# A change to a kernel

A Trainium2 kernel in Tile for eight cores. Each change is traced through the code before it is run; then its result is given, and at the end why.

## The inputs

From the reference program:

~~~python
kernel_name = 'mk_flamingo_gated_d1_seqx_r2_437b8b'
~~~

The reference program's inputs, by name, type and shape, before any split over the cores:

~~~text
x: bfloat16 [8, 1024, 512]
ctx_768: bfloat16 [8, 1024, 384]
g_xattn: bfloat16 [1]
g_ffn: bfloat16 [1]
L0_xattn_Wq: bfloat16 [512, 512]
L0_xattn_Wk: bfloat16 [384, 512]
L0_xattn_Wv: bfloat16 [384, 512]
L0_xattn_Wo: bfloat16 [512, 512]
L0_xattn_bo: bfloat16 [512]
L0_ffn_Wq: bfloat16 [512, 512]
L0_ffn_bq: bfloat16 [512]
L0_ffn_Wk: bfloat16 [512, 512]
L0_ffn_bk: bfloat16 [512]
L0_ffn_Wv: bfloat16 [512, 512]
L0_ffn_bv: bfloat16 [512]
L0_ffn_Wp: bfloat16 [512, 512]
L0_ffn_bp: bfloat16 [512]
L0_ffn_Wr: bfloat16 [15, 512]
L0_ffn_br: bfloat16 [15]
L0_ffn_Ws: bfloat16 [2, 512]
L0_ffn_bs: bfloat16 [2]
L0_ffn_temperature: bfloat16 [16, 1, 1]
L0_ffn_query_embedding: bfloat16 [16, 1, 32]
~~~

## The kernel

This version passes the check below. Parts that the changes do not touch are left out, as marked.

~~~python
from concourse import bass, mybir
from concourse.masks import make_identity
BF = mybir.dt.bfloat16
F32 = mybir.dt.float32
I32 = mybir.dt.int32
AF = mybir.ActivationFunctionType
ALU = mybir.AluOpType
AX = mybir.AxisListType
GROUPS = [list(range(8))]
LN_EPS = 1e-5
F_SHIFT = -28.0
R_LO = 1e-30
R_HI = 1e25
def input_shard_spec():
    allc = ("core_a", "core_b", "hbm")
    return {"x": (allc, None, None), "ctx_768": (allc, None, None)}
def exact_path(tc, ins, out):
    nc = tc.nc
    V, S, T, G, SP = nc.vector, nc.scalar, nc.tensor, nc.gpsimd, nc.sync
    gd = nc.dram_tensor("gath_exact", [8, 128, 4096], BF)
    def bcast(ap, p=128):
        return ap.unsqueeze(0).to_broadcast([p] + list(ap.shape))
    with tc.sbuf_pool(name="ec", bufs=1) as ec, tc.sbuf_pool(name="ew", bufs=2) as ew, \
            tc.psum_pool(name="es", bufs=2) as es, tc.psum_pool(name="et", bufs=1) as et, \
            tc.psum_pool(name="em", bufs=2) as em:
        def load(nm, shape, src, tag=None):
            t = ec.tile(shape, BF, name=nm, tag=tag or nm)
            SP.dma_start(out=t[:], in_=src)
            return t
        def load_w(nm, a):
            return load("e_" + nm, [128, a, 512], ins[nm][:, :].rearrange("(a p) o -> p a o", p=128), tag=f"wl{a}")
        def load_b(nm, ap, n):
            return load("e_" + nm, [128, n], bcast(ap))
        x_sb = load("e_x", [128, 8, 512], ins["x"][0].rearrange("(t p) d -> p t d", p=128))
        c_sb = load("e_c", [128, 8, 384], ins["ctx_768"][0].rearrange("(t p) d -> p t d", p=128))
        ident = ec.tile([128, 128], BF, name="e_id")
        make_identity(nc, ident[:])
        nhalf = ec.tile([128, 16], F32, name="e_nh")
        V.memset(nhalf[:], -0.5)
        g2 = ec.tile([128, 2], BF, name="e_g2")
        SP.dma_start(out=g2[:, 0:1], in_=bcast(ins["g_xattn"][:]))
        SP.dma_start(out=g2[:, 1:2], in_=bcast(ins["g_ffn"][:]))
        tg = ec.tile([128, 2], F32, name="e_tg")
# ... lines 44 to 48 left out
        sp = ec.tile([128, 16], F32, name="e_sp")
# ... lines 50 to 54 left out
        def tpose(dst, srcs, p=128):
            pt = et.tile([128, 8, 128], BF, name="e_tp")
            for i, s in enumerate(srcs):
                T.transpose(pt[:, i, 0:p], s, ident[0:p, 0:p])
            V.tensor_copy(dst, pt[:, 0:len(srcs), 0:p])
        def rows_T(dst, src, n):
            for t in range(8):
                tpose(dst[:, :, t * 128:(t + 1) * 128], [src[:, t, i * 128:(i + 1) * 128] for i in range(n)])
        def norm_T(dst, src):
            for t in range(8):
                st = ew.tile([128, 6], F32, name="e_st")
                mv = ew.tile([128, 2], F32, name="e_mv")
                V.bn_stats(st[:], src[:, t, :])
                V.bn_aggr(mv[:], st[:])
                rs = ew.tile([128, 1], F32, name="e_rs")
                G.tensor_scalar(rs[:], mv[:, 1:2], 1.0, LN_EPS, op0=ALU.mult, op1=ALU.add)
                G.tensor_tensor(rs[:], rs[:], nhalf[:, 0:1], op=ALU.pow)
                xn = ew.tile([128, 512], BF, name="e_xn")
                V.tensor_scalar(xn[:], src[:, t, :], mv[:, 0:1], rs[:], op0=ALU.subtract, op1=ALU.mult)
                tpose(dst[:, :, t * 128:(t + 1) * 128], [xn[:, i * 128:(i + 1) * 128] for i in range(4)])
        def cols(dst, w, n, src):
            for ct in range(4):
                for c in range(2):
                    p = em.tile([128, 512], F32, name="e_pj")
                    for i in range(n):
                        T.matmul(p[:], w[:, i, ct * 128:(ct + 1) * 128], src[:, i, c * 512:(c + 1) * 512],
                                 start=i == 0, stop=i == n - 1)
                    V.tensor_copy(dst[:, ct, c * 512:(c + 1) * 512], p[:])
        def rows(src, w, n, evac):
            for t in range(8):
                p = em.tile([128, 512], F32, name="e_pj")
                for i in range(n):
                    T.matmul(p[:], src[:, i, t * 128:(t + 1) * 128], w[:, i, :], start=i == 0, stop=i == n - 1)
                evac(t, p)
        def attend(dst, qT, kT, v, nh, hd, scale):
            for t in range(8):
                for h in range(nh):
                    r0, ct = (h * hd) % 128, (h * hd) // 128
                    s = es.tile([128, 1024], F32, name="e_s")
                    for c in range(2):
                        T.matmul(s[:, c * 512:(c + 1) * 512], qT[r0:r0 + hd, ct, t * 128:(t + 1) * 128],
                                 kT[r0:r0 + hd, ct, c * 512:(c + 1) * 512], start=True, stop=True)
                    nb = ew.tile([128, 1], F32, name="e_nb")
                    V.tensor_reduce(nb[:], s[:], axis=AX.X, op=ALU.max)
                    V.tensor_scalar(nb[:], nb[:], -scale, None, op0=ALU.mult)
                    p = ew.tile([128, 1024], BF, name="e_p")
                    sm = ew.tile([128, 1], F32, name="e_sm")
                    S.activation(p[:], s[:], AF.Exp, bias=nb[:], scale=scale, accum_out=sm[:])
                    V.reciprocal(sm[:], sm[:])
                    pT = ew.tile([128, 8, 128], BF, name="e_pT")
                    tpose(pT[:], [p[:, k * 128:(k + 1) * 128] for k in range(8)])
                    o = em.tile([128, 512], F32, name="e_pj")
                    for k in range(8):
                        T.matmul(o[:, 0:hd], pT[:, k, :], v[:, k, h * hd:(h + 1) * hd], start=k == 0, stop=k == 7)
                    V.tensor_scalar(dst[:, t, h * hd:(h + 1) * hd], o[:, 0:hd], sm[:], None, op0=ALU.mult)
        cT = ec.tile([128, 3, 1024], BF, name="e_cT")
        xT = ec.tile([128, 4, 1024], BF, name="e_xT")
        qT = ec.tile([128, 4, 1024], BF, name="e_qT")
        kT = ec.tile([128, 4, 1024], BF, name="e_kT")
        v = ec.tile([128, 8, 512], BF, name="e_v")
        o = ec.tile([128, 8, 512], BF, name="e_o")
        x2 = ec.tile([128, 8, 512], F32, name="e_x2")
        rows_T(cT, c_sb, 3)
        norm_T(xT, x_sb)
        cols(qT, load_w("L0_xattn_Wq", 4), 4, xT)
        cols(kT, load_w("L0_xattn_Wk", 3), 3, cT)
        rows(cT, load_w("L0_xattn_Wv", 3), 3, lambda t, p: V.tensor_copy(v[:, t, :], p[:]))
        attend(o, qT, kT, v, 8, 64, 64 ** -0.5)
        rows_T(xT, o, 4)
        bo = load_b("L0_xattn_bo", ins["L0_xattn_bo"][:], 512)
        def add_x(t, p):
            V.tensor_tensor(x2[:, t, :], p[:], bo[:], op=ALU.add)
            V.scalar_tensor_tensor(x2[:, t, :], x2[:, t, :], tg[:, 0:1], x_sb[:, t, :], op0=ALU.mult, op1=ALU.add)
        rows(xT, load_w("L0_xattn_Wo", 4), 4, add_x)
        norm_T(xT, x2)
        def load_wT(nm):
            w = load_w(nm, 4)
            wT = ec.tile([128, 4, 512], BF, name="e_wT", tag="wT")
            for it in range(4):
                tpose(wT[:, it, :].rearrange("p (a o) -> p a o", a=4), [w[:, a, it * 128:(it + 1) * 128] for a in range(4)])
            return wT
        bias = {n: load_b(f"L0_ffn_{n}", ins[f"L0_ffn_{n}"][:], 512) for n in ("bq", "bk", "bv", "bp")}
        qe = load_b("L0_ffn_query_embedding", ins["L0_ffn_query_embedding"][:, 0, :].flatten(), 512)
        def heads(ap):
            return ap.rearrange("p (h d) -> p h d", d=32)
        def q_row(t, p):
            q = ew.tile([128, 512], F32, name="e_q")
            V.tensor_tensor(q[:], p[:], bias["bq"][:], op=ALU.add)
            sq = ew.tile([128, 512], F32, name="e_sq")
            V.tensor_tensor(sq[:], q[:], q[:], op=ALU.mult)
            n = ew.tile([128, 16], F32, name="e_n")
            V.tensor_reduce(n[:], heads(sq[:]), axis=AX.X, op=ALU.add)
            G.tensor_tensor(n[:], n[:], nhalf[:], op=ALU.pow)
            V.tensor_tensor(heads(q[:]), heads(q[:]), n[:].unsqueeze(2).to_broadcast([128, 16, 32]), op=ALU.mult)
            V.tensor_tensor(o[:, t, :], q[:], qe[:], op=ALU.add)
        rows(xT, load_wT("L0_ffn_Wq"), 4, q_row)
        rows_T(qT, o, 4)
        def k_row(t, p):
            q = ew.tile([128, 512], F32, name="e_q")
            V.tensor_tensor(q[:], p[:], bias["bk"][:], op=ALU.add)
            V.tensor_tensor(heads(o[:, t, :]), heads(q[:]), sp[:].unsqueeze(2).to_broadcast([128, 16, 32]), op=ALU.mult)
        rows(xT, load_wT("L0_ffn_Wk"), 4, k_row)
        rows_T(kT, o, 4)
        rows(xT, load_wT("L0_ffn_Wv"), 4, lambda t, p: V.tensor_tensor(v[:, t, :], p[:], bias["bv"][:], op=ALU.add))
        attend(o, qT, kT, v, 16, 32, 1.0)
        rows_T(xT, o, 4)
        wrs = ec.tile([17, 512], BF, name="e_wrs")
        SP.dma_start(out=wrs[0:15, :], in_=ins["L0_ffn_Wr"][:, :])
        SP.dma_start(out=wrs[15:17, :], in_=ins["L0_ffn_Ws"][:, :])
        brs = ec.tile([128, 17], BF, name="e_brs")
        SP.dma_start(out=brs[:, 0:15], in_=bcast(ins["L0_ffn_br"][:]))
        SP.dma_start(out=brs[:, 15:17], in_=bcast(ins["L0_ffn_bs"][:]))
        wrsT = ec.tile([128, 4, 17], BF, name="e_wrsT")
        tpose(wrsT[:], [wrs[:, i * 128:(i + 1) * 128] for i in range(4)], 17)
        g = ec.tile([128, 8], F32, name="e_g")
        def gate(t, p):
            l = ew.tile([128, 17], F32, name="e_l")
            V.tensor_tensor(l[:], p[:, 0:17], brs[:], op=ALU.add)
            m8 = ew.tile([128, 8], F32, name="e_m8")
            V.max(m8[:], l[:, 0:15])
            m2 = ew.tile([128, 1], F32, name="e_m2")
            V.tensor_reduce(m2[:], l[:, 15:17], axis=AX.X, op=ALU.max)
            e = ew.tile([128, 20], F32, name="e_e")
            V.tensor_scalar(e[:, 0:15], l[:, 0:15], m8[:, 0:1], None, op0=ALU.subtract)
            V.tensor_scalar(e[:, 15:18], m8[:, 0:3], m8[:, 0:1], None, op0=ALU.subtract)
            V.tensor_scalar(e[:, 18:20], l[:, 15:17], m2[:], None, op0=ALU.subtract)
            S.activation(e[:], e[:], AF.Exp)
            sm = ew.tile([128, 3], F32, name="e_s3")
# ... lines 183 to 186 left out
            sw = ew.tile([128, 2], F32, name="e_sw")
            V.tensor_scalar(sw[:], e[:, 18:20], sm[:, 1:2], None, op0=ALU.mult)
            a = ew.tile([128, 2], F32, name="e_a")
            V.tensor_tensor(a[:, 0:1], sm[:, 2:3], sm[:, 0:1], op=ALU.mult)
            V.scalar_tensor_tensor(a[:, 0:1], a[:, 0:1], 3.0, sw[:, 1:2], op0=ALU.mult, op1=ALU.mult)
            V.tensor_reduce(a[:, 1:2], sw[:], axis=AX.X, op=ALU.add)
            V.scalar_tensor_tensor(a[:, 0:1], a[:, 1:2], sw[:, 0:1], a[:, 0:1], op0=ALU.mult, op1=ALU.add)
            V.tensor_scalar(g[:, t:t + 1], a[:, 0:1], 2.0, None, op0=ALU.mult)
        for t in range(8):
            p = em.tile([128, 512], F32, name="e_pj")
# ... lines 197 to 199 left out
        def fin(t, p):
            q = ew.tile([128, 512], F32, name="e_q")
            V.scalar_tensor_tensor(q[:], p[:], g[:, t:t + 1], bias["bp"][:], op0=ALU.mult, op1=ALU.add)
            V.scalar_tensor_tensor(o[:, t, :], q[:], tg[:, 1:2], x2[:, t, :], op0=ALU.mult, op1=ALU.add)
# ... lines 204 to 212 left out
def kernel(tc, ins, outs):
    nc = tc.nc
    out = outs[0]
    with tc.sbuf_pool(name="fl", bufs=1) as fl:
        bad = main_path(tc, ins, out, fl)
    with tc.If(bad != 0):
        exact_path(tc, ins, out)
def main_path(tc, ins, out, fl):
    nc = tc.nc
    V, S, T, G, SP = nc.vector, nc.scalar, nc.tensor, nc.gpsimd, nc.sync
    x_d = ins["x"][0]
    c_d = ins["ctx_768"][0]
    from contextlib import ExitStack
    with ExitStack() as es:
        cst = es.enter_context(tc.sbuf_pool(name="cst", bufs=1))
        wk = es.enter_context(tc.sbuf_pool(name="wk", bufs=2))
        pp = es.enter_context(tc.sbuf_pool(name="pp", bufs=10))
        ps = es.enter_context(tc.psum_pool(name="ps", bufs=1))
        ring = {"s": [0, 2], "ax": [6, 4], "af": [4], "mm": [7, 5]}
        turn = {"s": 0, "ax": 0, "af": 0, "mm": 0}
        def bank(kind, shape, dt):
            r = ring[kind]
            b = r[turn[kind] % len(r)]
            turn[kind] += 1
            n = "x".join(str(v) for v in shape[1:]) + ("b" if dt == BF else "")
            nm = f"{kind}{b}_{n}"
            return ps.tile(shape, dt, name=nm, tag=nm, offset=b * 2048)
        x_sb = cst.tile([128, 8, 512], BF, name="x_sb", tag="G0")
        x2 = cst.tile([128, 8, 512], F32, name="x2")
        c_sb = cst.tile([128, 8, 384], BF, name="c_sb", tag="A")
        cT = cst.tile([128, 3, 1024], BF, name="cT", tag="Y")
        xnT = cst.tile([128, 4, 1024], BF, name="xnT", tag="G1")
        wq = cst.tile([128, 4, 512], BF, name="wq", tag="B")
        wkk = cst.tile([128, 3, 512], BF, name="wkk")
        wv = cst.tile([128, 3, 512], BF, name="wv")
        wo = cst.tile([128, 4, 512], BF, name="wo")
        qT = cst.tile([128, 4, 1024], BF, name="qT", tag="G2")
        kT = cst.tile([128, 4, 1024], BF, name="kT", tag="G3")
        vx = cst.tile([128, 8, 8, 66], BF, name="vx")
        fkT = cst.tile([128, 4, 1024], BF, name="fkT")
        vf = cst.tile([128, 8, 16, 34], BF, name="vf")
        wT = [cst.tile([128, 4, 512], BF, name=f"wT{i}") for i in range(4)]
        wrsT = cst.tile([128, 4, 17], BF, name="wrsT")
        wrs = cst.tile([17, 512], BF, name="wrs")
        ident = cst.tile([128, 128], BF, name="ident")
        ones = cst.tile([128, 128], BF, name="ones")
        bo_b = cst.tile([128, 512], BF, name="bo_b")
        bq_b = cst.tile([128, 512], BF, name="bq_b")
        bv_b = cst.tile([128, 512], BF, name="bv_b")
        bp_b = cst.tile([128, 512], BF, name="bp_b")
        qe_b = cst.tile([128, 512], BF, name="qe_b")
        brs_b = cst.tile([128, 17], BF, name="brs_b")
        bk_c = cst.tile([128, 4], BF, name="bk_c")
        bk_f = cst.tile([128, 4], F32, name="bk_f")
        tm_r = cst.tile([128, 16], BF, name="tm_r")
        spk = cst.tile([128, 4], F32, name="spk")
        sp1 = cst.tile([128, 16], F32, name="sp1")
        bps = cst.tile([128, 512], F32, name="bps")
        bos = cst.tile([128, 512], F32, name="bos")
        g2 = cst.tile([128, 2], BF, name="g2")
        tg = cst.tile([128, 2], F32, name="tg")
        nhalf = cst.tile([128, 4], F32, name="nhalf")
        rr = cst.tile([128, 192], F32, name="rr")
        rx = rr[:, 0:64].rearrange("p (c a q h) -> p c a q h", c=4, a=4, q=2)
        rf = rr[:, 64:192].rearrange("p (c a q h) -> p c a q h", c=4, a=4, q=2)
        def bcast(ap, p=128):
            return ap.unsqueeze(0).to_broadcast([p] + list(ap.shape))
        SP.dma_start(out=x_sb[:, 0, :], in_=x_d[0:128, :])
        S.dma_start(out=x_sb[:, 1, :], in_=x_d[128:256, :])
        SP.dma_start(out=tm_r[:], in_=bcast(ins["L0_ffn_temperature"][:, 0, 0]))
        S.dma_start(out=c_sb[:, 0:2, :], in_=c_d[0:256, :].rearrange("(t p) c -> p t c", p=128))
        SP.dma_start(out=g2[:, 0:1], in_=bcast(ins["g_xattn"][:]))
        SP.dma_start(out=g2[:, 1:2], in_=bcast(ins["g_ffn"][:]))
        SP.dma_start(out=c_sb[:, 2:4, :], in_=c_d[256:512, :].rearrange("(t p) c -> p t c", p=128))
        S.dma_start(out=wkk[:], in_=ins["L0_xattn_Wk"][:, :].rearrange("(a p) o -> p a o", p=128))
        SP.dma_start(out=wq[:], in_=ins["L0_xattn_Wq"][:, :].rearrange("(a p) o -> p a o", p=128))
        SP.dma_start(out=c_sb[:, 4:8, :], in_=c_d[512:1024, :].rearrange("(t p) c -> p t c", p=128))
        SP.dma_start(out=wv[:], in_=ins["L0_xattn_Wv"][:, :].rearrange("(a p) o -> p a o", p=128))
        SP.dma_start(out=x_sb[:, 2:4, :], in_=x_d[256:512, :].rearrange("(t p) c -> p t c", p=128))
        SP.dma_start(out=x_sb[:, 4:8, :], in_=x_d[512:1024, :].rearrange("(t p) c -> p t c", p=128))
        wraw = []
        def load_raw(nm):
            w = wk.tile([128, 4, 512], BF, name="wraw", bufs=2)
            SP.dma_start(out=w[:], in_=ins[nm][:, :].rearrange("(a p) i -> p a i", p=128))
            wraw.append(w)
        load_raw("L0_ffn_Wk")
        load_raw("L0_ffn_Wq")
        SP.dma_start(out=wo[:], in_=ins["L0_xattn_Wo"][:, :].rearrange("(a p) o -> p a o", p=128))
        SP.dma_start(out=bo_b[:], in_=bcast(ins["L0_xattn_bo"][:]))
        with nc.allow_non_contiguous_dma(reason="tiny per-partition parameters"):
            SP.dma_start(out=bk_c[:], in_=ins["L0_ffn_bk"][:].rearrange("(t p) -> p t", p=128))
        SP.dma_start(out=bp_b[:], in_=bcast(ins["L0_ffn_bp"][:]))
        SP.dma_start(out=bq_b[:], in_=bcast(ins["L0_ffn_bq"][:]))
        SP.dma_start(out=qe_b[:], in_=bcast(ins["L0_ffn_query_embedding"][:, 0, :].flatten()))
        SP.dma_start(out=bv_b[:], in_=bcast(ins["L0_ffn_bv"][:]))
        SP.dma_start(out=wrs[0:15, :], in_=ins["L0_ffn_Wr"][:, :])
        SP.dma_start(out=wrs[15:17, :], in_=ins["L0_ffn_Ws"][:, :])
        SP.dma_start(out=brs_b[:, 0:15], in_=bcast(ins["L0_ffn_br"][:]))
        SP.dma_start(out=brs_b[:, 15:17], in_=bcast(ins["L0_ffn_bs"][:]))
        load_raw("L0_ffn_Wv")
        load_raw("L0_ffn_Wp")
        make_identity(nc, ident[:])
        V.memset(nhalf[:], -0.5)
        V.memset(ones[:], 1.0)
        G.memset(vx[:, :, :, 64:65], 1.0)
        G.memset(vf[:, :, :, 32:33], 1.0)
        def transpose4(dst, srcs, eng=None):
            n = len(srcs)
            p = bank("mm", [128, 4, 128], BF)
            for i, s in enumerate(srcs):
                T.transpose(p[:, i, :], s, ident[:])
            if eng is S:
                S.copy(dst, p[:, 0:n, :])
            else:
                V.tensor_copy(dst, p[:, 0:n, :])
        xn = {}
        def ln_a(src, c, i, key):
            if i == 0:
                xn[(key, c)] = (wk.tile([128, 2, 2], F32, name="mv", bufs=4), wk.tile([128, 2], F32, name="rs", bufs=4))
            mv, rs = xn[(key, c)]
            st = wk.tile([128, 6], F32, name="st", bufs=4)
            V.bn_stats(st[:], src[:, 2 * c + i, :])
            V.bn_aggr(mv[:, i, :], st[:])
            if i == 1:
                G.tensor_scalar(rs[:], mv[:, :, 1], 1.0, LN_EPS, op0=ALU.mult, op1=ALU.add)
                G.tensor_tensor(rs[:], rs[:], nhalf[:, 0:2], op=ALU.pow)
        def ln_b(src, c, key):
            mv, rs = xn.pop((key, c))
            for i in range(2):
                v = wk.tile([128, 512], BF, name="xn", bufs=4)
                V.tensor_scalar(v[:], src[:, 2 * c + i, :], mv[:, i, 0:1], rs[:, i:i + 1], op0=ALU.subtract, op1=ALU.mult)
                xn[(key, c, i)] = v
        def ln_c(dst, c, i, key, eng=None):
            v = xn.pop((key, c, i))
            t = 2 * c + i
            transpose4(dst[:, :, t * 128:(t + 1) * 128], [v[:, k * 128:(k + 1) * 128] for k in range(4)], eng)
        def x_lna(c):
            ln_a(x_sb, c, 0, "x")
            ln_a(x_sb, c, 1, "x")
        def x_lnb(c):
            ln_b(x_sb, c, "x")
        def x_lnc(c, i, eng=None):
            ln_c(xnT, c, i, "x", eng)
        def x_res(t):
            G.tensor_tensor(x2[:, t, :], x_sb[:, t, :], bos[:], op=ALU.add)
        def ctx_tile(t, eng=None):
            transpose4(cT[:, :, t * 128:(t + 1) * 128], [c_sb[:, t, i * 128:(i + 1) * 128] for i in range(3)], eng)
        def x_q(ct0, n, c, eng=None):
            p = bank("mm", [128, 2, 256], F32)
            for j in range(n):
                ct = ct0 + j
                for i in range(4):
                    T.matmul(p[:, j, :], wq[:, i, ct * 128:(ct + 1) * 128], xnT[:, i, c * 256:(c + 1) * 256],
                             start=i == 0, stop=i == 3, skip_group_check=True)
            (S.copy if eng is S else V.tensor_copy)(qT[:, ct0:ct0 + n, c * 256:(c + 1) * 256], p[:, 0:n, :])
        def x_k(ct, c, eng=None):
            p = bank("mm", [128, 512], F32)
            for i in range(3):
                T.matmul(p[:], wkk[:, i, ct * 128:(ct + 1) * 128], cT[:, i, c * 512:(c + 1) * 512],
                         start=i == 0, stop=i == 2)
            (S.copy if eng is S else V.tensor_copy)(kT[:, ct, c * 512:(c + 1) * 512], p[:])
        def x_v(t, eng=None):
            p = bank("mm", [128, 512], F32)
            for i in range(3):
                T.matmul(p[:], cT[:, i, t * 128:(t + 1) * 128], wv[:, i, :], start=i == 0, stop=i == 2)
            (S.copy if eng is S else V.tensor_copy)(vx[:, t, :, 0:64], p[:].rearrange("p (h d) -> p h d", d=64))
        def w_transpose(wi, it, eng=None):
            transpose4(wT[wi][:, it, :].rearrange("p (a o) -> p a o", a=4),
                       [wraw[(0, 2, 1, 3)[wi]][:, ot, it * 128:(it + 1) * 128] for ot in range(4)], eng)
        def wrs_transpose():
            p = bank("mm", [128, 4, 18], BF)
            for i in range(4):
                T.transpose(p[:, i, 0:17], wrs[:, i * 128:(i + 1) * 128], ident[0:17, 0:17])
            V.tensor_copy(wrsT[:], p[:, :, 0:17])
        P = {}
        acc = {}
        osb = {}
        late = {}
        def x_s(c, pr, kp):
            s = bank("s", [128, 2, 2, 256], F32)
            for k in range(2):
                for j in range(2):
                    kt = 2 * kp + k
                    T.matmul(s[:, j, k, :], kT[64 * j:64 * j + 64, pr, kt * 128:(kt + 1) * 128],
                             qT[64 * j:64 * j + 64, pr, c * 256:(c + 1) * 256],
                             start=True, stop=True, skip_group_check=True)
            p = pp.tile([128, 2, 2, 256], BF, name="p")
            S.activation(p[:], s[:], AF.Exp, scale=64 ** -0.5)
            P[("x", c, pr, kp)] = p
        def x_av(c, pr, kp):
            p = P.pop(("x", c, pr, kp))
            if kp == 0:
                acc["x"] = bank("ax", [128, 2, 2, 65], F32)
                if pr == 0:
                    osb[("x", c)] = wk.tile([128, 2, 512], BF, name="osx")
            a = acc["x"]
            for k in range(2):
                for j in range(2):
                    for q in range(2):
                        T.matmul(a[:, q, j, :], p[:, j, k, q * 128:(q + 1) * 128], vx[:, 2 * kp + k, 2 * pr + j, 0:65],
                                 start=kp == 0 and k == 0 and j == 0 and q == 0, stop=kp == 3 and k == 1,
                                 skip_group_check=True)
            if kp == 3:
                r = rx[:, c, pr]
                V.reciprocal(r, a[:, :, :, 64])
                V.tensor_tensor(osb[("x", c)][:, :, pr * 128:(pr + 1) * 128].rearrange("p q (h d) -> p q h d", d=64),
                                a[:, :, :, 0:64], r.unsqueeze(3).to_broadcast([128, 2, 2, 64]), op=ALU.mult)
        def f_s(c, Q, kp, us):
            ss = {u: bank("s", [128, 2, 2, 256], F32) for u in us}
            for k in range(2):
                for u in us:
                    for h in range(2):
                        j, kt = 2 * u + h, 2 * kp + k
                        T.matmul(ss[u][:, h, k, :], fkT[32 * j:32 * j + 32, Q, kt * 128:(kt + 1) * 128],
                                 late["fqT"][32 * j:32 * j + 32, Q, c * 256:(c + 1) * 256],
                                 start=True, stop=True, skip_group_check=True, tile_position=(32 * j, 0))
            for u in us:
                p = pp.tile([128, 2, 2, 256], BF, name="p")
                S.activation(p[:], ss[u][:], AF.Exp, bias=F_SHIFT)
                P[("f", c, Q, kp, u)] = p
        def f_av(c, Q, kp, u):
            split = c < 2
            p = P.pop(("f", c, Q, kp, u))
            first, last = split or kp == 0, split or kp == 3
            if first and u == 0:
                acc["f"] = bank("af", [128, 2, 4, 33], F32)
                if Q == 0 and kp == 0:
                    osb[("f", c)] = wk.tile([128, 2, 512], BF, name="osf")
                    if c == 0:
                        late["part"] = cst.tile([128, 2, 4, 264], F32, name="part", tag="B")
            a = acc["f"]
            for k in range(2):
                for j in range(2):
                    for q in range(2):
                        T.matmul(a[:, q, 2 * u + j, :], p[:, j, k, q * 128:(q + 1) * 128],
                                 vf[:, 2 * kp + k, 4 * Q + 2 * u + j, 0:33],
                                 start=first and u == 0 and k == 0 and j == 0 and q == 0,
                                 stop=last and k == 1, skip_group_check=True)
            if last and u == 1:
                src = a[:]
                if split:
                    pv = late["part"][:, c, Q].rearrange("p (q h d) -> p q h d", q=2, h=4)
                    if kp == 0:
                        V.tensor_copy(pv, a[:])
                    else:
                        V.tensor_tensor(pv, pv, a[:], op=ALU.add)
                    src = pv
                if kp == 3:
                    r = rf[:, c, Q]
                    V.reciprocal(r, src[:, :, :, 32])
                    V.tensor_tensor(osb[("f", c)][:, :, Q * 128:(Q + 1) * 128].rearrange("p q (h d) -> p q h d", d=32),
                                    src[:, :, :, 0:32], r.unsqueeze(3).to_broadcast([128, 2, 4, 32]), op=ALU.mult)
        oT = {}
        def xp1(t, eng=None):
            o = osb[("x", t // 2)]
            oT[t] = wk.tile([128, 4, 128], BF, name="oT", bufs=3)
            transpose4(oT[t][:], [o[:, t % 2, i * 128:(i + 1) * 128] for i in range(4)], eng)
        def xp2(t):
            p = bank("mm", [128, 512], F32)
            o = oT.pop(t)
            for i in range(4):
                T.matmul(p[:], o[:, i, :], wo[:, i, :], start=i == 0, stop=i == 3)
            V.scalar_tensor_tensor(x2[:, t, :], p[:], tg[:, 0:1], x2[:, t, :], op0=ALU.mult, op1=ALU.add)
            ln_a(x2, t // 2, t % 2, "y")
        def y_lnb(c):
            ln_b(x2, c, "y")
        def xp3(t, eng=None):
            if t == 0:
                late["ynT"] = cst.tile([128, 4, 1024], BF, name="ynT", tag="Y")
            ln_c(late["ynT"], t // 2, t % 2, "y", eng)
        def x_bp(t):
            G.tensor_tensor(x2[:, t, :], x2[:, t, :], bps[:], op=ALU.add)
        def f_k(cp, c):
            p = bank("mm", [128, 2, 256], F32)
            for j in range(2):
                ct = 2 * cp + j
                for i in range(4):
                    T.matmul(p[:, j, :], wT[0][:, i, ct * 128:(ct + 1) * 128], late["ynT"][:, i, c * 256:(c + 1) * 256],
                             start=i == 0, stop=i == 3, skip_group_check=True)
            for j in range(2):
                ct = 2 * cp + j
                V.tensor_scalar(fkT[:, ct, c * 256:(c + 1) * 256], p[:, j, :], bk_f[:, ct:ct + 1], spk[:, ct:ct + 1],
                                op0=ALU.add, op1=ALU.mult)
        def f_v(t):
            p = bank("mm", [128, 512], F32)
            for i in range(4):
                T.matmul(p[:], late["ynT"][:, i, t * 128:(t + 1) * 128], wT[1][:, i, :], start=i == 0, stop=i == 3)
            V.tensor_tensor(vf[:, t, :, 0:32], p[:].rearrange("p (h d) -> p h d", d=32),
                            bv_b[:].rearrange("p (h d) -> p h d", d=32), op=ALU.add)
        qrow = {}
        def f_q1(t):
            c, i = t // 2, t % 2
            if i == 0:
                qrow[c] = [wk.tile([128, 2, 512], F32, name="qr", bufs=1), wk.tile([128, 32], F32, name="qs")]
            qr, qs = qrow[c]
            p = bank("mm", [128, 512], F32)
            for k in range(4):
                T.matmul(p[:], late["ynT"][:, k, t * 128:(t + 1) * 128], wT[2][:, k, :], start=k == 0, stop=k == 3)
            V.tensor_tensor(qr[:, i, :], p[:], bq_b[:], op=ALU.add)
            sq = wk.tile([128, 512], F32, name="sq", bufs=3)
            G.tensor_tensor(sq[:], qr[:, i, :], qr[:, i, :], op=ALU.mult)
            qrow[(c, i, "sq")] = sq
        def f_q1b(t):
            c, i = t // 2, t % 2
            qs, sq = qrow[c][1], qrow.pop((c, i, "sq"))
            V.tensor_reduce(qs[:, i * 16:(i + 1) * 16], sq[:].rearrange("p (h d) -> p h d", d=32), axis=AX.X, op=ALU.add)
        def f_q2(c):
            qr, a = qrow[c]
            y = wk.tile([128, 32], F32, name="qy")
            u = wk.tile([128, 32], F32, name="qu")
            h = wk.tile([128, 32], F32, name="qh")
            V.tensor_scalar(u[:].bitcast(I32), a[:].bitcast(I32), 1, None, op0=ALU.logical_shift_right)
            V.tensor_scalar(y[:].bitcast(I32), u[:].bitcast(I32), -1.0, float(0x5F3759DF), op0=ALU.mult, op1=ALU.add)
            V.tensor_scalar(h[:], a[:], -0.5, None, op0=ALU.mult)
            for _ in range(3):
                V.tensor_tensor(u[:], y[:], y[:], op=ALU.mult)
                V.tensor_tensor(u[:], u[:], h[:], op=ALU.mult)
                V.scalar_tensor_tensor(y[:], u[:], 1.5, y[:], op0=ALU.add, op1=ALU.mult)
            for i in range(2):
                m = wk.tile([128, 512], F32, name="sq", bufs=3)
                G.tensor_tensor(m[:].rearrange("p (h d) -> p h d", d=32), qr[:, i, :].rearrange("p (h d) -> p h d", d=32),
                                y[:, i * 16:(i + 1) * 16].unsqueeze(2).to_broadcast([128, 16, 32]), op=ALU.mult)
                qb = wk.tile([128, 512], BF, name="qb", bufs=4)
                G.tensor_tensor(qb[:], m[:], qe_b[:], op=ALU.add)
                qrow[(c, i)] = qb
        def f_q3(t, eng=None):
            qb = qrow.pop((t // 2, t % 2))
            if t == 0:
                late["fqT"] = cst.tile([128, 4, 1024], BF, name="fqT", tag="A")
            transpose4(late["fqT"][:, :, t * 128:(t + 1) * 128], [qb[:, k * 128:(k + 1) * 128] for k in range(4)], eng)
        hT = {}
        def fp0(c, Q):
            if Q == 0:
                hT[c] = wk.tile([128, 2, 4, 128], BF, name="hT")
            p = bank("mm", [128, 4, 128], BF)
            for i in range(2):
                T.transpose(p[:, i, :], osb[("f", c)][:, i, Q * 128:(Q + 1) * 128], ident[:])
            V.tensor_copy(hT[c][:, :, Q, :], p[:, 0:2, :])
        gt = {}
        def fp1(c):
            lg = bank("mm", [128, 2, 17], F32)
            for i in range(2):
                for k in range(4):
                    T.matmul(lg[:, i, :], hT[c][:, i, k, :], wrsT[:, k, :], start=i == 0 and k == 0, stop=k == 3,
                             skip_group_check=True)
            n = 2
            ls = wk.tile([128, n, 17], F32, name="ls")
            V.tensor_tensor(ls[:], lg[:], brs_b[:].unsqueeze(1).to_broadcast([128, n, 17]), op=ALU.add)
            e = wk.tile([128, n, 20], F32, name="e")
            m8 = wk.tile([128, n, 8], F32, name="m8")
            m2 = wk.tile([128, n], F32, name="m2")
# ... lines 564 to 570 left out
        def fp1e(c):
            S.activation(gt[c][:], gt[c][:], AF.Exp)
        def fp2(c):
            n = 2
            e = gt[c]
            sm = wk.tile([128, n, 3], F32, name="sm")
# ... lines 577 to 579 left out
            rc = wk.tile([128, n, 2], F32, name="rc")
            V.reciprocal(rc[:], sm[:, :, 0:2])
            sw = wk.tile([128, n, 2], F32, name="sw")
            V.tensor_tensor(sw[:], e[:, :, 18:20], rc[:, :, 1:2].to_broadcast([128, n, 2]), op=ALU.mult)
            g = wk.tile([128, n], F32, name="g")
            gs = wk.tile([128, n], F32, name="gs")
# ... lines 586 to 592 left out
            gt[("res", c)] = wk.tile([128, 2, 512], BF, name="res")
        def fp3(c, i):
            p = bank("mm", [128, 512], F32)
            for k in range(4):
                T.matmul(p[:], hT[c][:, i, k, :], wT[3][:, k, :], start=k == 0, stop=k == 3)
            V.scalar_tensor_tensor(gt[("res", c)][:, i, :], p[:], gt[c][:, i:i + 1], x2[:, 2 * c + i, :],
                                   op0=ALU.mult, op1=ALU.add)
        def send(c, i):
            t = 2 * c + i
            gd = cst.tile([128, 8, 512], BF, name=f"gd{t}", tag=f"G{t % 4}")
            with tc.collective(replica_groups=GROUPS, shared_outs=[gd[:]], sems=1) as cc:
                (recv,) = cc.sems
                inc = cc.remote_dma_broadcast_einops(gd[:], gt[("res", c)][:, i, :], remote_sem=recv,
                                                     repeat="R p f -> S p R f")
                cc.wait_inc(recv, inc, acquire=[gd[:]])
            SP.dma_start(out=out[:, t * 128:(t + 1) * 128, :].rearrange("r p d -> p r d"), in_=gd[:])
        cnt = fl.tile([128, 3], F32, name="cnt")
        cntb = fl.tile([128, 1], BF, name="cntb")
        okm = fl.tile([128, 192], F32, name="okm")
        flag = fl.tile([128, 1], I32, name="flag")
        flags = fl.tile([128, 8, 1], I32, name="flags")
        fsum = fl.tile([128, 1], I32, name="fsum")
        def in_range(lo, hi, k):
            V.tensor_scalar(okm[:, lo:hi], rr[:, lo:hi], R_LO, None, op0=ALU.is_ge)
            V.scalar_tensor_tensor(okm[:, lo:hi], rr[:, lo:hi], R_HI, okm[:, lo:hi], op0=ALU.is_le, op1=ALU.mult)
            V.tensor_reduce(cnt[:, k:k + 1], okm[:, lo:hi], axis=AX.X, op=ALU.add)
        def share_flag():
            V.tensor_tensor(cntb[:], cnt[:, 0:1], cnt[:, 1:2], op=ALU.add)
            p = bank("mm", [128, 1], F32)
            T.matmul(p[:], ones[:], cntb[:], start=True, stop=True)
            V.tensor_scalar(flag[:], p[:], float(128 * 192) - 0.5, None, op0=ALU.is_lt)
            with tc.collective(replica_groups=GROUPS, shared_outs=[flags[:]], sems=1) as cc:
                (recv,) = cc.sems
                inc = cc.remote_dma_broadcast_einops(flags[:], flag[:], remote_sem=recv, repeat="R p f -> S p R f")
                cc.wait_inc(recv, inc, acquire=[flags[:]])
            V.tensor_reduce(fsum[:], flags[:, :, 0], axis=AX.X, op=ALU.max)
        def params():
            V.scalar_tensor_tensor(sp1[:], tm_r[:], -1.0, tm_r[:], op0=ALU.mult, op1=ALU.min)
            S.activation(sp1[:], sp1[:], AF.Exp)
            S.activation(sp1[:], sp1[:], AF.Ln, bias=1.0)
            S.activation(tg[:], g2[:], AF.Exp, scale=2.0)
        def params2():
            V.scalar_tensor_tensor(sp1[:], tm_r[:], 0.0, sp1[:], op0=ALU.max, op1=ALU.add)
            for g in range(4):
                V.tensor_scalar(spk[32 * g:32 * g + 32, :],
                                sp1[32 * g:32 * g + 32, :].rearrange("p (t g) -> p t g", g=4)[:, :, g],
                                32.0 ** -0.5, None, op0=ALU.mult)
            V.tensor_copy(bk_f[:], bk_c[:])
            V.tensor_scalar(tg[:], tg[:], 1.0, None, op0=ALU.add)
            V.reciprocal(tg[:], tg[:])
            V.tensor_scalar(tg[:], tg[:], -2.0, 1.0, op0=ALU.mult, op1=ALU.add)
        def scaled_biases():
            V.tensor_scalar(bos[:], bo_b[:], tg[:, 0:1], None, op0=ALU.mult)
            V.tensor_scalar(bps[:], bp_b[:], tg[:, 1:2], None, op0=ALU.mult)
        xs = [(c, pr, kp) for c in range(4) for pr in range(4) for kp in range(4)]
        fu = [(c, Q, kp, u) for c, kps in ((0, (0,)), (0, (1,)), (1, (0,)), (1, (1,)))
              for kp in kps for Q in range(4) for u in range(2)]
        units = [("x",) + v for v in xs[:36]]
        left = [("x",) + v for v in xs[36:]]
        for v in fu:
            units.append(("f",) + v)
            if left:
                units.append(left.pop(0))
        quads = [(c, Q, kp) for kp in (2, 3) for c in range(2) for Q in range(4)]
        quads += [(c, Q, kp) for c in range(2, 4) for Q in range(4) for kp in range(4)]
        bgx, bgf = {}, {}
        def at(i, *tasks):
            bgx.setdefault(i, []).extend(tasks)
        def af(i, *tasks):
            bgf.setdefault(i, []).extend(tasks)
        at(0, (ctx_tile, 4, S), (ctx_tile, 5, S), (x_q, 1, 1, 0), (ctx_tile, 6, S), (ctx_tile, 7, S), (x_k, 0, 1, S))
        at(1, (x_k, 1, 0, S), (x_v, 0))
        at(2, (x_v, 1), (x_v, 2, S), (x_q, 2, 2, 0), (x_lna, 1))
        at(3, (x_k, 1, 1, S), (x_v, 3))
        at(4, (x_v, 4), (x_k, 2, 0, S), (x_lnb, 1), (x_lna, 2))
        at(5, (x_v, 5, S), (x_v, 6))
        at(6, (x_k, 2, 1, S), (x_v, 7), (params2,))
        at(7, (x_k, 3, 0, S), (scaled_biases,), (x_lnc, 1, 0, S))
        at(8, (x_lnc, 1, 1, S), (x_lnb, 2), (x_res, 0))
        at(9, (x_k, 3, 1, S), (x_lna, 3))
        at(10, (x_q, 0, 2, 1), (x_lnc, 2, 0, S), (x_res, 1))
        at(11, (x_lnc, 2, 1, S), (x_lnb, 3))
        at(12, (x_q, 2, 2, 1), (x_res, 2))
        at(13, (x_lnc, 3, 0, S)); at(14, (x_lnc, 3, 1, S), (x_res, 3))
        at(16, (x_res, 4)); at(17, (x_res, 5)); at(19, (x_res, 6)); at(20, (x_res, 7))
        for it in range(4):
            at(15 + it // 2, (w_transpose, 0, it, S))
            at(21 + it // 2, (w_transpose, 2, it, S))
            at(28 + it, (w_transpose, 1, it, S))
            at(68 + 2 * it, (w_transpose, 3, it, S))
        at(78, (wrs_transpose,))
        at(24, (x_q, 0, 2, 2)); at(31, (x_q, 2, 2, 2))
        at(33, (x_q, 0, 2, 3)); at(35, (x_q, 2, 2, 3))
        def post_x(add, c, b):
            for n, task in zip(b, ((xp1, 2 * c, S), (xp1, 2 * c + 1, S), (xp2, 2 * c), (xp2, 2 * c + 1), (y_lnb, c),
                                   (xp3, 2 * c, S), (xp3, 2 * c + 1, S), (f_k, 0, c), (f_k, 1, c),
                                   (x_bp, 2 * c), (x_bp, 2 * c + 1))):
                add(n, task)
        def q_tasks(add, c, b):
            for n, task in zip(b, ((f_q1, 2 * c), (f_q1, 2 * c + 1), (f_q1b, 2 * c), (f_q1b, 2 * c + 1), (f_q2, c),
                                   (f_q3, 2 * c), (f_q3, 2 * c + 1))):
                add(n, task)
        post_x(at, 0, (18, 18, 19, 20, 22, 23, 24, 26, 27, 36, 37))
        q_tasks(at, 0, (25, 26, 27, 28, 28, 33, 34))
        post_x(at, 1, (35, 35, 36, 37, 39, 41, 42, 44, 45, 58, 60))
        q_tasks(at, 1, (46, 48, 49, 50, 51, 57, 58))
        post_x(at, 2, (63, 63, 64, 65, 67, 69, 71, 73, 75, 90, 92))
        post_x(af, 3, (0, 0, 1, 1, 2, 3, 3, 4, 5, 20, 21))
        q_tasks(af, 2, (7, 8, 8, 9, 9, 13, 14))
        q_tasks(af, 3, (21, 22, 22, 23, 23, 29, 30))
        at(32, (f_v, 0)); at(34, (f_v, 1)); at(47, (f_v, 2)); at(49, (f_v, 3))
        at(80, (f_v, 4)); at(84, (f_v, 5)); af(6, (f_v, 6)); af(7, (f_v, 7))
        def post_f(c, b):
            for n, task in zip(b, ((fp1, c), (fp1e, c), (fp2, c), (fp3, c, 0), (fp3, c, 1), (send, c, 0), (send, c, 1))):
                af(n, task)
        post_f(0, (16, 17, 17, 18, 19, 19, 20))
        post_f(1, (20, 21, 21, 24, 25, 25, 26))
        post_f(2, (35, 36, 36, 37, 38, 38, 39))
        af(40, (in_range, 0, 160, 0))
        EP = mybir.EngineType
        with tc.manual_schedule(engines={EP.PE, EP.Activation, EP.DVE, EP.Pool}):
            x_lna(0)
            params()
            ctx_tile(0, S)
            ctx_tile(1, S)
            x_lnb(0)
            ctx_tile(2, S)
            ctx_tile(3, S)
            x_lnc(0, 0)
            x_lnc(0, 1)
            x_k(0, 0, S)
            x_q(0, 1, 0)
            def score(n):
                un = units[n]
                if un[0] == "x":
                    x_s(*un[1:])
                else:
                    f_s(un[1], un[2], un[3], (un[4],))
            pend = []
            def do_av():
                un = pend.pop(0)
                (x_av if un[0] == "x" else f_av)(*un[1:])
            score(0)
            for i, un in enumerate(units):
                if i == 32:
                    ring["ax"] = [6]
                if i + 1 < len(units):
                    score(i + 1)
                pend.append(un)
                if len(pend) > 1 and i >= 6:
                    do_av()
                if len(pend) > 1 and i >= 9:
                    do_av()
                for fn, *a in bgx.get(i, []):
                    fn(*a)
            while pend:
                do_av()
            ring.update(s=[0, 2, 4], af=[6], mm=[7])
            f_s(*quads[0], (0, 1))
            for i, st in enumerate(quads):
                if i + 1 < len(quads):
                    f_s(*quads[i + 1], (0, 1))
                pend += [("f",) + st + (u,) for u in range(2)]
                tasks = bgf.get(i, [])
                for fn, *a in tasks[:1]:
                    fn(*a)
                if len(pend) > 2:
                    do_av()
                    do_av()
                    pc, pQ, pk = quads[i - 1]
                    if pk == 3:
                        bgf.setdefault(i + 1, []).insert(0, (fp0, pc, pQ))
                for fn, *a in tasks[1:]:
                    fn(*a)
            ring.update(mm=[7, 0, 1, 2, 3])
            while pend:
                do_av()
            fp0(3, 3)
            fp1(3)
            in_range(160, 192, 1)
# ... lines 773 to 781 left out
~~~

## The check

Each version is built for the chip and then run in the instruction-level simulator with its race detector on. The run must end, and the outputs must be finite and agree with the reference within bounds. A version can fail by a data race, a semaphore race, a deadlock, NaN or inf, wrong values, a read of memory that it has not written, or a refusal by the build. The simulator fills memory that was never written with NaN and refuses most reads of bytes that still belong to an earlier tile. Tile gives a tile its slot at its first write; tiles of one tag take their slots in the order in which the code first writes them, while other ready work may be reordered; a deadlock over slots is found when the kernel is built.

## Change 1, to the kernel above

~~~diff
--- before.py
+++ after.py
@@ -279,13 +279,13 @@
             return ap.unsqueeze(0).to_broadcast([p] + list(ap.shape))
         SP.dma_start(out=x_sb[:, 0, :], in_=x_d[0:128, :])
         S.dma_start(out=x_sb[:, 1, :], in_=x_d[128:256, :])
+        SP.dma_start(out=c_sb[:, 0:2, :], in_=c_d[0:256, :].rearrange("(t p) c -> p t c", p=128))
+        S.dma_start(out=wkk[:], in_=ins["L0_xattn_Wk"][:, :].rearrange("(a p) o -> p a o", p=128))
         SP.dma_start(out=tm_r[:], in_=bcast(ins["L0_ffn_temperature"][:, 0, 0]))
-        S.dma_start(out=c_sb[:, 0:2, :], in_=c_d[0:256, :].rearrange("(t p) c -> p t c", p=128))
         SP.dma_start(out=g2[:, 0:1], in_=bcast(ins["g_xattn"][:]))
         SP.dma_start(out=g2[:, 1:2], in_=bcast(ins["g_ffn"][:]))
+        S.dma_start(out=wq[:], in_=ins["L0_xattn_Wq"][:, :].rearrange("(a p) o -> p a o", p=128))
         SP.dma_start(out=c_sb[:, 2:4, :], in_=c_d[256:512, :].rearrange("(t p) c -> p t c", p=128))
-        S.dma_start(out=wkk[:], in_=ins["L0_xattn_Wk"][:, :].rearrange("(a p) o -> p a o", p=128))
-        SP.dma_start(out=wq[:], in_=ins["L0_xattn_Wq"][:, :].rearrange("(a p) o -> p a o", p=128))
         SP.dma_start(out=c_sb[:, 4:8, :], in_=c_d[512:1024, :].rearrange("(t p) c -> p t c", p=128))
         SP.dma_start(out=wv[:], in_=ins["L0_xattn_Wv"][:, :].rearrange("(a p) o -> p a o", p=128))
         SP.dma_start(out=x_sb[:, 2:4, :], in_=x_d[256:512, :].rearrange("(t p) c -> p t c", p=128))
@@ -314,6 +314,8 @@
         make_identity(nc, ident[:])
         V.memset(nhalf[:], -0.5)
         V.memset(ones[:], 1.0)
+        junk = wk.tile([128, 512], BF, name="junk", tag="osf")
+        V.memset(junk[:], 0.0)
         G.memset(vx[:, :, :, 64:65], 1.0)
         G.memset(vf[:, :, :, 32:33], 1.0)
         def transpose4(dst, srcs, eng=None):
@@ -371,6 +373,12 @@
                 T.matmul(p[:], wkk[:, i, ct * 128:(ct + 1) * 128], cT[:, i, c * 512:(c + 1) * 512],
                          start=i == 0, stop=i == 2)
             (S.copy if eng is S else V.tensor_copy)(kT[:, ct, c * 512:(c + 1) * 512], p[:])
+        def x_k2(ct, c, eng=None):
+            p = bank("mm", [128, 256], F32)
+            for i in range(3):
+                T.matmul(p[:], wkk[:, i, ct * 128:(ct + 1) * 128], cT[:, i, c * 256:(c + 1) * 256],
+                         start=i == 0, stop=i == 2)
+            (S.copy if eng is S else V.tensor_copy)(kT[:, ct, c * 256:(c + 1) * 256], p[:])
         def x_v(t, eng=None):
             p = bank("mm", [128, 512], F32)
             for i in range(3):
@@ -437,7 +445,7 @@
             if first and u == 0:
                 acc["f"] = bank("af", [128, 2, 4, 33], F32)
                 if Q == 0 and kp == 0:
-                    osb[("f", c)] = wk.tile([128, 2, 512], BF, name="osf")
+                    osb[("f", c)] = wk.tile([128, 2, 512], BF, name="osf", tag="osf")
                     if c == 0:
                         late["part"] = cst.tile([128, 2, 4, 264], F32, name="part", tag="B")
             a = acc["f"]
@@ -649,10 +657,9 @@
               for kp in kps for Q in range(4) for u in range(2)]
         units = [("x",) + v for v in xs[:36]]
         left = [("x",) + v for v in xs[36:]]
-        for v in fu:
-            units.append(("f",) + v)
-            if left:
-                units.append(left.pop(0))
+        for i in range(0, 32, 2):
+            units += [("f",) + v for v in fu[i:i + 2]] + left[:2]
+            left = left[2:]
         quads = [(c, Q, kp) for kp in (2, 3) for c in range(2) for Q in range(4)]
         quads += [(c, Q, kp) for c in range(2, 4) for Q in range(4) for kp in range(4)]
         bgx, bgf = {}, {}
@@ -660,13 +667,13 @@
             bgx.setdefault(i, []).extend(tasks)
         def af(i, *tasks):
             bgf.setdefault(i, []).extend(tasks)
-        at(0, (ctx_tile, 4, S), (ctx_tile, 5, S), (x_q, 1, 1, 0), (ctx_tile, 6, S), (ctx_tile, 7, S), (x_k, 0, 1, S))
-        at(1, (x_k, 1, 0, S), (x_v, 0))
-        at(2, (x_v, 1), (x_v, 2, S), (x_q, 2, 2, 0), (x_lna, 1))
-        at(3, (x_k, 1, 1, S), (x_v, 3))
-        at(4, (x_v, 4), (x_k, 2, 0, S), (x_lnb, 1), (x_lna, 2))
-        at(5, (x_v, 5, S), (x_v, 6))
-        at(6, (x_k, 2, 1, S), (x_v, 7), (params2,))
+        at(0, (ctx_tile, 4), (ctx_tile, 5), (x_q, 1, 1, 0, S), (x_k2, 0, 2), (ctx_tile, 6), (ctx_tile, 7), (x_k2, 0, 3))
+        at(1, (x_k, 1, 0, S))
+        at(2, (x_k, 1, 1, S), (x_v, 0), (x_q, 2, 2, 0, S), (x_lna, 1))
+        at(3, (x_v, 1), (x_v, 2, S), (x_lnb, 1))
+        at(4, (x_v, 3), (x_v, 4), (x_k, 2, 0, S), (x_lna, 2))
+        at(5, (x_v, 5, S), (x_v, 6), (x_v, 7))
+        at(6, (x_k, 2, 1, S), (params2,))
         at(7, (x_k, 3, 0, S), (scaled_biases,), (x_lnc, 1, 0, S))
         at(8, (x_lnc, 1, 1, S), (x_lnb, 2), (x_res, 0))
         at(9, (x_k, 3, 1, S), (x_lna, 3))
@@ -683,9 +690,9 @@
         at(78, (wrs_transpose,))
         at(24, (x_q, 0, 2, 2)); at(31, (x_q, 2, 2, 2))
         at(33, (x_q, 0, 2, 3)); at(35, (x_q, 2, 2, 3))
-        def post_x(add, c, b):
-            for n, task in zip(b, ((xp1, 2 * c, S), (xp1, 2 * c + 1, S), (xp2, 2 * c), (xp2, 2 * c + 1), (y_lnb, c),
-                                   (xp3, 2 * c, S), (xp3, 2 * c + 1, S), (f_k, 0, c), (f_k, 1, c),
+        def post_x(add, c, b, eng=S):
+            for n, task in zip(b, ((xp1, 2 * c, eng), (xp1, 2 * c + 1, eng), (xp2, 2 * c), (xp2, 2 * c + 1), (y_lnb, c),
+                                   (xp3, 2 * c, eng), (xp3, 2 * c + 1, eng), (f_k, 0, c), (f_k, 1, c),
                                    (x_bp, 2 * c), (x_bp, 2 * c + 1))):
                 add(n, task)
         def q_tasks(add, c, b):
@@ -697,7 +704,7 @@
         post_x(at, 1, (35, 35, 36, 37, 39, 41, 42, 44, 45, 58, 60))
         q_tasks(at, 1, (46, 48, 49, 50, 51, 57, 58))
         post_x(at, 2, (63, 63, 64, 65, 67, 69, 71, 73, 75, 90, 92))
-        post_x(af, 3, (0, 0, 1, 1, 2, 3, 3, 4, 5, 20, 21))
+        post_x(af, 3, (0, 0, 1, 1, 2, 3, 3, 4, 5, 20, 21), None)
         q_tasks(af, 2, (7, 8, 8, 9, 9, 13, 14))
         q_tasks(af, 3, (21, 22, 22, 23, 23, 29, 30))
         at(32, (f_v, 0)); at(34, (f_v, 1)); at(47, (f_v, 2)); at(49, (f_v, 3))
@@ -711,40 +718,44 @@
         af(40, (in_range, 0, 160, 0))
         EP = mybir.EngineType
         with tc.manual_schedule(engines={EP.PE, EP.Activation, EP.DVE, EP.Pool}):
+            warm = bank("mm", [128, 512], F32)
+            for _ in range(12):
+                T.matmul(warm[:, 0:384], ones[:, 0:128], junk[:, 0:384], start=True, stop=True)
             x_lna(0)
             params()
-            ctx_tile(0, S)
-            ctx_tile(1, S)
+            ctx_tile(0)
+            ctx_tile(1)
             x_lnb(0)
-            ctx_tile(2, S)
-            ctx_tile(3, S)
+            x_k2(0, 0)
             x_lnc(0, 0)
             x_lnc(0, 1)
-            x_k(0, 0, S)
             x_q(0, 1, 0)
+            ctx_tile(2)
+            ctx_tile(3)
+            x_k2(0, 1)
             def score(n):
-                un = units[n]
-                if un[0] == "x":
-                    x_s(*un[1:])
+                if units[n][0] == "x":
+                    x_s(*units[n][1:])
+                    x_s(*units[n + 1][1:])
                 else:
-                    f_s(un[1], un[2], un[3], (un[4],))
+                    f_s(*units[n][1:4], (0, 1))
             pend = []
             def do_av():
                 un = pend.pop(0)
                 (x_av if un[0] == "x" else f_av)(*un[1:])
             score(0)
-            for i, un in enumerate(units):
+            for i in range(0, len(units), 2):
                 if i == 32:
                     ring["ax"] = [6]
-                if i + 1 < len(units):
-                    score(i + 1)
-                pend.append(un)
-                if len(pend) > 1 and i >= 6:
-                    do_av()
-                if len(pend) > 1 and i >= 9:
-                    do_av()
-                for fn, *a in bgx.get(i, []):
-                    fn(*a)
+                pend += units[i:i + 2]
+                if i >= 6:
+                    for _ in range(min(4, len(pend) - 2)):
+                        do_av()
+                for j in (i, i + 1):
+                    for fn, *a in bgx.get(j, []):
+                        fn(*a)
+                if i + 2 < len(units):
+                    score(i + 2)
             while pend:
                 do_av()
             ring.update(s=[0, 2, 4], af=[6], mm=[7])
@@ -754,15 +765,16 @@
                     f_s(*quads[i + 1], (0, 1))
                 pend += [("f",) + st + (u,) for u in range(2)]
                 tasks = bgf.get(i, [])
-                for fn, *a in tasks[:1]:
+                n1 = 1 if tasks and tasks[0][0] is not fp0 else 0
+                for fn, *a in tasks[:n1]:
                     fn(*a)
                 if len(pend) > 2:
                     do_av()
                     do_av()
                     pc, pQ, pk = quads[i - 1]
                     if pk == 3:
-                        bgf.setdefault(i + 1, []).insert(0, (fp0, pc, pQ))
-                for fn, *a in tasks[1:]:
+                        bgf.setdefault(i + 1, []).append((fp0, pc, pQ))
+                for fn, *a in tasks[n1:]:
                     fn(*a)
             ring.update(mm=[7, 0, 1, 2, 3])
             while pend:
~~~

### Trace

1. Hunks in order.
- Input DMAs: `c_sb[:, 0:2]` goes to SP; `wkk` moves up and `wq` moves to S; `tm_r` is issued later on SP.
- `junk` [128,512] BF in `wk`, tag "osf", is zeroed by V; `osf` now names that tag.
- `x_k2` is a 256-column form of `x_k`, PSUM tag `mm{7,5}_256`.
- `units` takes f and x in pairs.
- `at(0..6)` is re-dealt; `post_x` gains `eng`.
- 12 warm matmuls go into an "mm" bank; the opening is reordered; scoring works per pair; the loop steps by 2.
- `fp0` is appended instead of inserted first, with `n1` choosing what runs before the AVs.

2. DMAs. Each destination still has one writer per slice: `wq[:]` from S, `wkk[:]` from S, `c_sb[:, 0:2]` from SP. These are plain copies, legal on HWDGE. Tag "B" still sees `wq` first, then `part`. Tile puts in the waits for readers. The SP block at the third `wraw` load comes after every other input load but the fourth `wraw` load, so nothing the early transposes need sits behind it.

3. `junk`. Does it squeeze "osf" (2 slots)? First writes run junk, osf0, osf1, osf2, osf3. The junk readers are the 12 warm matmuls, first in the PE order, so its slot is free long before osf0's first write at quad 8. osf2 first writes after quad 19 (i=20) and needs osf0's readers `fp0(0,Q)`, the last at step 13. osf3 first writes at i=36, and `fp0(1,3)` runs at step 17. The slot is sized to the larger shape, already present, so there is no growth.

4. Warm matmuls. `ones[:, 0:128]` and `junk[:, 0:384]` are both memset beforehand. The output is 384 fp32 = 1536 B in bank 7, each with start and stop. Nothing reads it. The next user of bank 7 is `ctx_tile(1)` (turn 2), another TensorE write. The Trainium skill's TensorE page says matmuls start and complete in program order, and both use full rows, so no row-tile conflict arises.

5. Opening order. `ctx_tile(0)`, `(1)` fill cT 0:256, then `x_k2(0,0)` reads exactly that. `x_lnc(0,0)`, `(0,1)` fill xnT 0:256 before `x_q(0,1,0)`. `ctx_tile(2)`, `(3)` precede `x_k2(0,1)`. `score(0)` does units 0 and 1, reading kT block 0 columns 0:512, both halves written. `score(2)` ends trip i=0 and needs columns 512:1024: `x_k2(0,2)` and `(0,3)` are in `at(0)`, each after its context tiles.

6. Later kT/qT reads, with `score(i+2)` after the tasks of i and i+1.
- score(4): `x_k(1,0)` at 1, `x_q(1,1,0)` at 0. score(6), end of i=4: `x_k(1,1)` at 2.
- score(8), end of i=6: `x_k(2,0)` at 4, `x_q(2,2,0)` at 2. score(10): `x_k(2,1)` at 6.
- score(12): `x_k(3,0)` at 7. score(14): `x_k(3,1)` at 9.
- score(16), end of i=14: `x_q(0,2,1)` at 10, with `x_lnc(1,*)` at 7, 8. score(32): `x_q(0,2,2)` at 24.
None reads ahead of its writer.

7. AV and pp slots (10). Live p tiles: 2 after score(0), then 4, 6, 8 after score(6). At i=6 pend is 8, min(4,6)=4 AVs, then score(8) makes 6 live. At i=8 pend is 6, 4 AVs; from i=10 on, 2 per trip. The peak of 8 is within 10. Could the first AV outrun vx? At i=6 it takes units 0..3, needing vx tiles 0..7; `x_v` 0 is in `at(2)`, 1 and 2 in `at(3)`, 3 and 4 in `at(4)`, 5..7 in `at(5)`, all issued by the end of i=4. The column of ones was memset.

8. Pairing. 36 x units, then 16 groups of two f and up to two x: left is 28, so 14 full groups; total 36+32+28=96, even. In `fu` u is innermost, so `units[n]` and `units[n+1]` share (c,Q,kp) and `f_s(..., (0, 1))` sets both P keys. An x pair also starts on an even index. `i == 32` is hit since i is even.

9. Banks in the paired f_s. `ss[u][:, h, k, :]`: h strides 2*256*4 = 2048 B, one bank; in the units loop u=0 and u=1 take bank pairs 0-1 and 2-3. Row tile 32*j thus has its own bank, as the skill's PSUM page demands of concurrent row tiles. x_s separates its 64-row tiles by j the same way.

10. Accumulators. From i=10 on, at step i units below i are done. Group n=7 uses bank 4 and ends in units 30, 31, AV'd at i=32; n=8 takes 6 under the new ring at i=34. The first f_av is at i=38 in bank 4. An f pair opens and evacuates bank 4 together, and an x group over units 38, 39, 42, 43 stays in bank 6, so no `first_mm` clears a live group.

11. Post tasks. `xp1(0)` at 18: units below 18 are done, covering c=0. c=1 ends at unit 31, `xp1(2)` at 35 runs in i=34. c=2 is xs 32..47; xs 47 is unit 59, done at i=60, used in i=62. c=3 ends at unit 91, before the quads. f score(36), end of i=34: `f_k(0,0)` at 26, `f_q3` at 33, 34. score(52): `f_k` for c=1 at 44, 45. score(68): `f_q3(2)`, `(3)` at 57, 58. `part` overlays `wq`, last read by `x_q(2,2,3)` at 35, before its first write at i=38.

12. LN buffers. `x_lnb(1)` at 3 follows `x_lna(1)` at 2; `x_lnc(1,1)` precedes `x_lnb(2)` in step 8. Four `xn` slots suffice. `scaled_biases` (7) precedes `x_res(0)` (8), and `params2` (6) precedes it.

13. fp0 appended. Does any fp1 run before its `fp0(c,3)`? c=0: quad 11, fp0 at step 13, fp1 at 16. c=1: 17 against 20. c=2: 33 against 35. c=3: quad 47 is handled explicitly after the loop. A list holding only fp0 gives `n1` = 0, and it then runs after the AVs; nothing is dropped. hT: `fp0(2,0)` at 21 after `fp3(0,1)` at 19; `fp0(3,0)` at 37 after `fp3(1,1)` at 25. With every slot's last reader earlier in code order, the `wraw` slots apart, which are loaded on SP, the in-order engines form no cycle.

14. Left-out parts of fp1 and fp2 do not touch the moved tasks as far as the prints show. `post_x(..., None)` only selects `V.tensor_copy`, legal from PSUM into bf16 SBUF.

15. Weighing: no fault found. The riskiest new access is the first x_av at i=6 on vx 0..7, closed by `at(5, (x_v, 5, S), (x_v, 6), (x_v, 7))` running in trip i=4. Next is the shared "osf" tag, closed by the early warm matmuls. The forecast is a pass.

Verdict before the run: it passes the check (chance of passing: 88 in 100).

### Result

The version passed the check.

## Why change 1 passed

A near version read memory that it had not written, or went out of bounds:

~~~text
concourse.bass_interp.WorkerFailure: Worker process crashed during simulation: 1 (exit code 1), 2 (exit code 1), 3 (exit code 1), 4 (exit code 1), 5 (exit code 1), 6 (exit code 1), 7 (exit code 1), 8 (exit code 1)
Worker 1 raised RuntimeError: Attempt to read data for sbuf tensor vx_120 (id: 17) accessed memory that's partially uninitialized
(The other workers' errors are in this exception's `raised`, and on stderr.)
~~~

From that version to this one:

~~~diff
--- before.py
+++ after.py
@@ -673,6 +673,6 @@
         at(3, (x_v, 1), (x_v, 2, S), (x_lnb, 1))
         at(4, (x_v, 3), (x_v, 4), (x_k, 2, 0, S), (x_lna, 2))
-        at(5, (x_v, 5, S), (x_v, 6))
-        at(6, (x_k, 2, 1, S), (x_v, 7), (params2,))
+        at(5, (x_v, 5, S), (x_v, 6), (x_v, 7))
+        at(6, (x_k, 2, 1, S), (params2,))
         at(7, (x_k, 3, 0, S), (scaled_biases,), (x_lnc, 1, 0, S))
         at(8, (x_lnc, 1, 1, S), (x_lnb, 2), (x_res, 0))
~~~

The place most likely to break was the first `x_av` burst. The new loop does `pend += units[i:i + 2]`, then for `i >= 6` runs up to four `do_av()`, and only then the `bgx` tasks of `i` and `i + 1`. At i=6 `pend` holds 8, so units 0 to 3 are consumed; unit 3 has kp=3 and reads `vx[:, 2 * kp + k, ...]`, tiles 6 and 7. The passing line `at(5, (x_v, 5, S), (x_v, 6), (x_v, 7))` runs in trip i=4, ahead of that read.

In the near version `(x_v, 7)` stood in `at(6)`, which runs after the burst in the same trip. A read that precedes its writer in the code is given no wait on it, so tile 7 held only the column that `G.memset(vx[:, :, :, 64:65], 1.0)` wrote. The message says `vx_120` was "partially uninitialized", which fits; it does not name the matmul, but by the code unit 3's matmuls are the first to read tile 7, and the repair moves only that tile's writer ahead of them.

In the kernel before the change `(x_v, 7)` also stood in `at(6)`. There one AV ran per trip at 6, 7 and 8, so unit 3 came at i=9. The deciding rule, that code order sets which write a read waits for, is how Tile tracks accesses; the message and the repair are consistent with it.

The trace in hindsight. The forecast was right. Step 7 decided it: it worked out four AVs at i=6 on units 0 to 3, named vx tiles 0 to 7 as needed, and placed `x_v` 5 to 7 by the end of i=4. Step 15 then named exactly that access and its closing line. Recounted: pend 8 and 6 at i=6 and i=8, live tiles peaking at 8 of 10, 36+32+28=96 units, `fp0(0,3)` at step 13 against `fp1` at 16, c=2 ending at unit 59. The result settles the doubts on the "osf" tag, the paired banks and the appended `fp0`, for the simulator only; a chip run was not run. Step 14 leaned on left-out lines of `fp1` and `fp2`.

To carry over. When a software-pipelined loop is re-stepped so that consumers drain several units before the trip's background tasks, recompute the trip in which each producer task now runs and compare it with the first consumer of every tile it writes.
